# A change to a kernel

A Trainium2 kernel in raw Bass. Each change is traced through the code before it is run; then its result is given, and at the end why.

## The inputs

The reference program's inputs, by name, type and shape:

~~~text
x: float32 [2, 256, 64, 64]
L0_conv_gamma: float32 [256]
L0_conv_beta: float32 [256]
L0_conv_W_in: float32 [1024, 256]
L0_conv_conv_w: float32 [512, 1, 4]
L0_conv_conv_b: float32 [512]
L0_conv_W_xp: float32 [48, 512]
L0_conv_W_dt: float32 [512, 16]
L0_conv_b_dt: float32 [512]
L0_conv_A_log: float32 [512, 16]
L0_conv_D: float32 [512]
L0_conv_W_out: float32 [256, 512]
L0_conv_W1: float32 [1024, 256]
L0_conv_b1: float32 [1024]
L0_conv_W2: float32 [256, 1024]
L0_conv_b2: float32 [256]
L0_ffn_W_gat: float32 [256, 16]
L0_ffn_att_src: float32 [4, 4]
L0_ffn_att_dst: float32 [4, 4]
L0_ffn_b_gat: float32 [16]
L0_ffn_ln_gamma: float32 [16]
L0_ffn_ln_beta: float32 [16]
L0_ffn_W1: float32 [4, 256, 512]
L0_ffn_b1: float32 [4, 512]
L0_ffn_W2: float32 [4, 512, 256]
L0_ffn_b2: float32 [4, 256]
L0_ffn_edge_index: int32 [2, 1048576]
L1_conv_weight: float32 [256, 256, 3, 3]
L1_conv_bias: float32 [256]
L1_conv_mask: float32 [256, 256, 6, 6]
L1_ffn_W_gat: float32 [256, 16]
L1_ffn_att_src: float32 [4, 4]
L1_ffn_att_dst: float32 [4, 4]
L1_ffn_b_gat: float32 [16]
L1_ffn_ln_gamma: float32 [16]
L1_ffn_ln_beta: float32 [16]
L1_ffn_W1: float32 [4, 256, 512]
L1_ffn_b1: float32 [4, 512]
L1_ffn_W2: float32 [4, 512, 256]
L1_ffn_b2: float32 [4, 256]
L1_ffn_edge_index: int32 [2, 1048576]
~~~

## The kernel

This version passes the check below. Parts that the changes do not touch are left out, as marked.

~~~python
from contextlib import ExitStack
import numpy as np
import concourse.bass as bass
from concourse import mybir
F32 = mybir.dt.float32
BF16 = mybir.dt.bfloat16
I32 = mybir.dt.int32
U32 = mybir.dt.uint32
ALU = mybir.AluOpType
ACT = mybir.ActivationFunctionType
AX = mybir.AxisListType
P = 128
B, C, HW = 2, 256, 64
L = HW * HW
M = B * L
KB = C // P
T = 512
# ... lines 18 to 28 left out
    def sb(self, name, shape, dt=F32):
        return self.ctx.enter_context(self.nc.sbuf_tensor(f"{self.name}_{name}", shape, dt))
    def ps(self, name, shape, dt=F32):
        return self.ctx.enter_context(self.nc.psum_tensor(f"{self.name}_{name}", shape, dt))
    def sem(self, name):
        s = self.nc.alloc_semaphore(name=f"{self.name}_{name}")
        self.sems.append(s)
        return s
# ... lines 37 to 64 left out
        sb, ps, sem = ph.sb, ph.ps, ph.sem
# ... lines 66 to 76 left out
        ones_mean, ident = sb("ones_mean", [P, P]), sb("ident", [P, P])
        d_diag = sb("d_diag", [P, HM, P])
        eps, one = sb("eps", [P, 1]), sb("one", [P, 1])
        xt, xc, y2, res = (sb(n, [P, KB, T]) for n in ("xt", "xc", "y2", "res"))
        yn = sb("yn", [P, B, KB, T])
        xm = sb("xm", [P, MB, T + 3])
        sq, ea = xm[:, 0:KB, 0:T], xm[:, :, 0:T]
# ... lines 84 to 93 left out
        bank = ps("bank", [P, 8, T])
        B_BANK, DBU, Y_BANK, TURN = 0, 2, 4, 6
        weights_in, a_exp, consts, dd_s, rows_out = (sem(n) for n in ("weights_in", "a_exp", "consts", "dd", "rows_out"))
        x_in_s, res_in, x_stored, out_free = sem("x_in"), sem("res_in"), sem("x_stored"), sem("out_free")
        mean, cent, sqd, var, lns, rst, nrm, yn_s = (sem(n) for n in ("mean", "cent", "sqd", "var", "lns", "rst", "nrm", "yn"))
# ... lines 99 to 119 left out
                def load(q, i, b):
                    if not is_first(q):
                        sp.wait_ge(cent, q)
                    sp.dma_start(xt[:], x_in[b].rearrange("(k p) t -> p k t", p=P)[:, :, bass.ds(i * T, T)]).then_inc(x_in_s, 16)
# ... lines 124 to 143 left out
                def load_residual(i, b):
                    sp.dma_start(res[:], x_in[b].rearrange("(k p) t -> p k t", p=P)[:, :, bass.ds(i * T, T)]).then_inc(res_in, 16)
# ... lines 146 to 231 left out
                def mean_of(q):
                    pe.wait_ge(x_in_s, 16 * q + 16)
                    if not is_first(q):
                        pe.wait_ge(relu_s, MB * q)
                    if not is_early(q):
                        pe.wait_ge(x1_s, KB * (q - 1))
                    for kb in range(KB):
                        mm = pe.matmul(bank[:, TURN], ones_mean[:], xt[:, kb], start=kb == 0, stop=kb == KB - 1)
                    mm.then_inc(mean, 1)
                def var_of(q):
                    pe.wait_ge(sqd, q + 1)
                    for kb in range(KB):
                        mm = pe.matmul(bank[:, TURN], ones_mean[:], sq[:, kb], start=kb == 0, stop=kb == KB - 1)
                    mm.then_inc(var, 1)
# ... lines 246 to 393 left out
                def square(q):
                    act.wait_ge(cent, q + 1)
                    if not is_first(q):
                        act.wait_ge(dt_s, q)
                    act.activation(sq, xc[:], ACT.Square).then_inc(sqd, 1)
                def root(q):
                    act.wait_ge(var, q + 1)
                    act.activation(bank[:, TURN], bank[:, TURN], ACT.Ln, bias=eps[:], scale=SCALE_BOTH).then_inc(lns, 1)
                    act.wait_ge(lns, q + 1)
                    act.activation(bank[:, TURN], bank[:, TURN], ACT.Exp, scale=-0.5).then_inc(rst, 1)
# ... lines 404 to 537 left out
                def centre(q):
                    dve.wait_ge(mean, q + 1)
                    if not is_first(q):
                        dve.wait_ge(yn_s, KB * q)
                    dve.tensor_tensor(xc[:], xt[:], bcast(bank[:, TURN], KB), ALU.subtract).then_inc(cent, 1)
# ... lines 543 to 618 left out
NB = M // P
HEADS, EXPERTS = 4, 4
HC = HEADS * EXPERTS
# ... lines 622 to 626 left out
SUB = T // P
# ... lines 628 to 640 left out
class Graph:
    def __init__(self, nc, ctx, name):
        def sb(n, shape, dt=F32):
            return ctx.enter_context(nc.sbuf_tensor(f"{name}_{n}", shape, dt))
        self.h = sb("h", [P, NB, TW])
        self.a_dst = sb("a_dst", [P, NB, HEADS])
        self.top = sb("top", [P, HEADS])
        self.last = sb("last", [P, TW])
        self.count = sb("count", [P, NB])
# ... lines 650 to 656 left out
        self.tn = nc.dram_tensor(f"{name}_tn", (B, C, L), F32, kind="Internal").ap()
def rows(ap, n=P):
# ... lines 659 to 662 left out
        sb, ps, sem = ph.sb, ph.ps, ph.sem
        w_gat = sb("w_gat", [P, KB, HC])
        att = sb("att", [P, 2, HC])
        ones_mean, eps = sb("ones_mean", [P, P]), sb("eps", [P, 1])
        xt, xc, sq, tn = (sb(n, [P, B, KB, T]) for n in ("xt", "xc", "sq", "tn"))
        lnv, rstd = sb("lnv", [P, T]), sb("rstd", [P, B, T])
        prod, part_top = sb("prod", [P, 2, SUB, HC]), sb("part_top", [P, HEADS])
# ... lines 670 to 675 left out
        weights_in, consts, free = (sem(n) for n in ("weights_in", "consts", "free"))
        x_loaded, stored = [sem("x_loaded0"), sem("x_loaded1")], [sem("stored0"), sem("stored1")]
        mean, cent, sqd, var, lns, rst, tn_s = (sem(n) for n in ("mean", "cent", "sqd", "var", "lns", "rst", "tn"))
        hp_s, h_s, prod_s, a_s, top_s, all_top, tabled, last_s = (sem(n) for n in ("hp", "h", "prod", "a", "top", "all_top", "tabled", "last"))
# ... lines 680 to 714 left out
                def mean_of(s, i, b):
                    pe.wait_ge(x_loaded[b], 16 * i + 16)
                    pe.wait_ge(cent, s + 1)
                    for kb in range(KB):
                        mm = pe.matmul(mean_b[:, b], ones_mean[:], xt[:, b, kb], start=kb == 0, stop=kb == KB - 1)
                    mm.then_inc(mean, 1)
# ... lines 721 to 746 left out
                def square(s, b):
                    act.wait_ge(cent, s + 3)
                    act.wait_ge(var, s + 1)
                    act.activation(sq[:, b], xc[:, b], ACT.Square).then_inc(sqd, 1)
# ... lines 751 to 768 left out
                def centre(s, b):
                    dve.wait_ge(mean, s + 1)
                    dve.wait_ge(tn_s, s + 1)
                    dve.wait_ge(sqd, s + 1)
                    dve.tensor_tensor(xc[:, b], xt[:, b], bcast(mean_b[:, b], KB), ALU.subtract).then_inc(cent, 1)
# ... lines 774 to 877 left out
     field_s, ff_s, him_s, rows_s, dsts_s, logit_s, lrelu_s, diff_s, weight_s, val_s, lo_s, rhs_s, sum_s, agg_s) = sems
    with ExitStack() as ctx:
        def sb(n, shape, dt=F32):
            return ctx.enter_context(nc.sbuf_tensor(f"{name}_{n}", shape, dt))
# ... lines 882 to 901 left out
        bank = ps("bank", [P, 3, 512])
# ... lines 903 to 1032 left out
        sb, ps, sem = ph.sb, ph.ps, ph.sem
# ... lines 1034 to 1058 left out
        rows_s = [sem("rows0"), sem("rows1")]
# ... lines 1060 to 1062 left out
        weights_in = sem("weights_in")
# ... lines 1064 to 1265 left out
def experts_phase(nc, name, w, g, x_in, x_out):
    with Phase(nc, name) as ph:
        sb, ps, sem = ph.sb, ph.ps, ph.sem
# ... lines 1269 to 1272 left out
        tmp, last_far, a = (sb(n, [P, NB, HC]) for n in ("tmp", "last_far", "a"))
        ahead = sb("ahead", [P, NB, EXPERTS, EXPERTS])
        mu, var, m1 = sb("mu", [P, NB]), sb("var", [P, NB]), sb("m1", [P, NB])
        eps = sb("eps", [P, 1])
        loaded, eps_s, diag, logit_s, lrelu_s, diff_s, exp_s = (
            sem(n) for n in ("loaded", "eps", "diag", "logit", "lrelu", "diff", "exp"))
        shift_s, far_s, last_far_s, own_s, den_s, sum_s, agg_s = (sem(n) for n in ("shift", "farc", "last_far", "own", "den", "sum", "agg"))
# ... lines 1280 to 1291 left out
        tn, xt, xo = (sb(n, [P, 2, KB, T]) for n in ("tn", "xt", "xo"))
# ... lines 1293 to 1298 left out
        consts = sem("consts")
        in_s, stored = [sem("in0"), sem("in1")], [sem("stored0"), sem("stored1")]
        free, gt_s, up_s, hid_s, down_s, bias_s, acc_s, turn_s, out_s = (
            sem(n) for n in ("free", "gt", "up", "hid", "down", "bias", "acc", "turn", "out"))
        E_ = EXPERTS
        with nc.Block() as block:
            @block.sync
            def _(sp):
                for t, n in ((b_gat, "b_gat"), (ln_g, "ln_gamma"), (ln_b, "ln_beta")):
                    sp.dma_start(t[:], rows(w[n])).then_inc(loaded, 16)
                with sp.Fori(0, TI) as i:
                    for b in range(B):
                        s = i * B + b
                        at = bass.ds(i * T, T)
# ... lines 1313 to 1316 left out
            def _(pool):
                pool.memset(ident[:], 0.0).then_inc(consts, 1)
                pool.wait_ge(consts, 1)
                pool.affine_select(out=ident[:], in_=ident[:], compare_op=ALU.not_equal, fill=1.0, base=0,
                                   pattern=[[-1, P]], channel_multiplier=1).then_inc(consts, 1)
# ... lines 1322 to 1334 left out
            def _(pe):
                pe.wait_ge(consts, 2)
                with pe.Fori(0, TI) as i:
                    for b in range(B):
                        s = i * B + b
                        pe.wait_ge(in_s[b], 32 * i + 32)
                        for e in range(E_ + 1):
# ... lines 1342 to 1347 left out
                            if e > 0:
                                pe.wait_ge(hid_s, FEB * (E_ * s + e) + FEB)
                                for sub in range(SUB):
                                    n = SUB * (E_ * s + e - 1) + sub
                                    pe.wait_ge(acc_s, n - 1 + SUB)
                                    half = down[:, sub % 2, 0]
# ... lines 1354 to 1363 left out
            def _(act):
# ... lines 1365 to 1385 left out
            def _(dve):
# ... lines 1387 to 1435 left out
                dve.tensor_tensor(s4[:], s4[:], col(var[:]).to_broadcast([P, NB, EXPERTS]), ALU.mult).then_inc(s4_s, 1)
# ... lines 1437 to 1442 left out
                for k in range(EXPERTS):
                    for j0, j1, op in ((0, k, ALU.is_ge), (k + 1, EXPERTS, ALU.is_gt)):
                        if j1 > j0:
                            dve.tensor_tensor(ahead[:, :, k, j0:j1], s4[:, :, j0:j1], s4[:, :, k:k + 1].to_broadcast([P, NB, j1 - j0]), op).then_inc(ahead_s, 1)
                    if k == 0:
                        dve.wait_ge(max_s, 1)
                        dve.tensor_tensor(e4[:], s4[:], col(m1[:]).to_broadcast([P, NB, EXPERTS]), ALU.subtract).then_inc(less_s, 1)
# ... lines 1450 to 1459 left out
                dve.tensor_tensor(g.gate[:], e4[:], col(m1[:]).to_broadcast([P, NB, EXPERTS]), ALU.mult).then_inc(gate_s, 1)
                dve.wait_ge(gate_s, 1)
                with dve.Fori(0, TI) as i:
                    for b in range(B):
# ... lines 1464 to 1486 left out
                        dve.tensor_tensor(xo[:, b], turned[:], xt[:, b], ALU.add).then_inc(out_s, 1)
TILE_OUT, TILE_IN, KERNEL = 4, 6, 3
NT = HW // TILE_OUT
TP = TILE_IN * TILE_IN
HALF_T = NT // 2
HALF_R = HW // 2
N_T = HALF_T * NT
ROWS = HALF_R + 2
WIDE = HW + 2
def kernel_points_phase(nc, name, w, points):
    with Phase(nc, name) as ph:
        sb, sem = ph.sb, ph.sem
        k9 = sb("k9", [P, KB, KERNEL, KERNEL, C])
        half = sb("half", [P, TILE_IN, KERNEL, C])
        mask = sb("mask", [P, TILE_IN, TILE_IN, C])
        s0, s1 = sb("s0", [P, TILE_IN, C]), sb("s1", [P, TILE_IN, C])
        one = sb("one", [P, 1])
        loaded, mask_in, step, masked = sem("loaded"), [sem(f"mask_in{k}") for k in range(TILE_IN)], sem("step"), sem("masked")
        one_s, kept = sem("one"), sem("kept")
# ... lines 1506 to 1508 left out
        with nc.Block() as block:
            @block.sync
            def _(sp):
                for kb in range(KB):
                    sp.dma_start(k9[:, kb].rearrange("p i j o -> p (i j o)"), k_d[:, kb]).then_inc(loaded, 16)
                for n, (kb, t) in enumerate(chunks):
                    if kb:
                        sp.wait_ge(masked, n - TILE_IN + 1)
                    sp.dma_start(mask[:, t], mask_d[:, kb, t]).then_inc(mask_in[t], 16)
            @block.gpsimd
            def _(pool):
                pool.memset(one[:], 1.0).then_inc(one_s, 1)
            @block.scalar
            def _(act):
                act.wait_ge(one_s, 1)
                for kb, t in chunks:
                    act.wait_ge(mask_in[t], 16 * kb + 16)
                    act.activation(mask[:, t], mask[:, t], ACT.Identity, scale=-1.0, bias=one[:]).then_inc(kept, 1)
            @block.vector
            def _(dve):
                done = [0]
                def then(ins):
                    ins.then_inc(step, 1)
                    done[0] += 1
                    dve.wait_ge(step, done[0])
                def expand(w0, w1, w2, out, n):
# ... lines 1535 to 1538 left out
                    for k, op in ((1, ALU.add), (2, ALU.subtract)):
                        then(dve.tensor_tensor(b, a, w1, op))
                        then(dve.tensor_scalar(out(k), b, -1.0 / 6, None, ALU.mult))
                    then(dve.scalar_tensor_tensor(out=a, in0=w0, scalar=0.25, in1=w2, op0=ALU.mult, op1=ALU.add))
                    for k, f in ((3, 0.5), (4, -0.5)):
                        then(dve.scalar_tensor_tensor(out=b, in0=w1, scalar=f, in1=a, op0=ALU.mult, op1=ALU.add))
                        then(dve.tensor_scalar(out(k), b, 1.0 / 6, None, ALU.mult))
                dve.wait_ge(loaded, 16 * KB)
                for kb in range(KB):
                    expand(k9[:, kb, 0], k9[:, kb, 1], k9[:, kb, 2], lambda t: half[:, t], KERNEL)
                    expand(half[:, :, 0], half[:, :, 1], half[:, :, 2], lambda u: points[:, kb, u], TILE_IN)
                    for t in range(TILE_IN):
                        n = kb * TILE_IN + t
                        dve.wait_ge(kept, n + 1)
                        dve.tensor_tensor(points[:, kb, :, t], points[:, kb, :, t], mask[:, t], ALU.mult).then_inc(masked, 1)
                dve.wait_ge(masked, KB * TILE_IN)
# ... lines 1555 to 1784 stand in the diff
        with nc.sbuf_tensor(f"{name}_near_key", [P, EC + PICKS], F32) as near_key, nc.sbuf_tensor(f"{name}_far_key", [P, EC], F32) as far_key:
            features_phase(nc, f"{name}_features", w, g, x_in, near_key, far_key)
            edges_phase(nc, f"{name}_edges", w, g, near_key, far_key)
            rest_passes(nc, f"{name}_rest", g, near_key, far_key, rest_sems)
        experts_phase(nc, f"{name}_experts", w, g, x_in, x_out)
def build(nc, a, out):
    x1, x2, x3 = (nc.dram_tensor(n, (B, C, L), F32, kind="Internal").ap() for n in ("x1", "x2", "x3"))
    rest_sems = [nc.alloc_semaphore(name=f"rest_{n}") for n in REST_SEMS]
    def layer(prefix):
        return {k[len(prefix):]: v for k, v in a.items() if k.startswith(prefix)}
    mamba_phase(nc, layer("L0_conv_"), a["x"], x1)
    graph_experts(nc, "g0", layer("L0_ffn_"), x1, x2, rest_sems)
    conv = layer("L1_conv_")
    with nc.sbuf_tensor("points", [P, KB, TILE_IN, TILE_IN, C], F32) as points:
        kernel_points_phase(nc, "kernels", conv, points)
# ... lines 1800 to 1824 left out
~~~

## The check

Each version is built for the chip and then run in the instruction-level simulator with its race detector on. The run must end, and the outputs must be finite and agree with the reference within bounds. A version can fail by a data race, a semaphore race, a deadlock, NaN or inf, wrong values, a read of memory that it has not written, or a refusal by the build. The simulator fills memory that was never written with NaN and refuses most reads of bytes that still belong to an earlier tile. The race detector takes semaphore waits and drains, with what follows from them, as order. Queue order serves between TensorE's matmuls and transposes, except in the row-tile case below; on another engine it does not order a compute instruction's write after an earlier compute instruction's read, whatever the distance. It also counts as data races, when nothing orders them, two engines on one PSUM bank and 32-partition quadrant, reads included; two matmuls from different row tiles of one tiling mode into one bank and quadrant; and two Pool instructions in which different Q7 cores both read or both write the same 16 partitions, the cores being counted from each operand's start partition. A wait on an engine's compute instruction covers its earlier compute instructions. Most reads of SBUF or PSUM bytes last written under another tensor's name are refused, padding included.

## Change 1, to the kernel above

~~~diff
--- before.py
+++ after.py
@@ -1555,230 +1555,414 @@
 def winograd_phase(nc, name, w, points, x_in, x_out):
     with Phase(nc, name) as ph:
         sb, ps, sem = ph.sb, ph.ps, ph.sem
-        ones_mean, eps, bias = sb("ones_mean", [P, P]), sb("eps", [P, 1]), sb("bias", [P, KB])
-        v = sb("v", [P, KB, ROWS, WIDE])
-        xt, sq = sb("xt", [P, 2, KB, T]), sb("sq", [P, KB, T])
-        r = sb("r", [P, TILE_IN, HALF_T, WIDE])
-        pts = sb("pts", [P, KB, TILE_IN, TILE_IN, N_T])
+        same, other = sb("same", [P, P]), sb("other", [P, P])
+        eps, bias = sb("eps", [P, 1]), sb("bias", [P, KB])
+        PHASE, RUN = TILE_OUT, NT + 1
+        SPAN, G3 = PHASE * RUN - 1, TILE_IN // 2
+        v = sb("v", [P, KB, ROWS, PHASE, RUN])
+        xt, sq, rstd = sb("xt", [P, 2, KB, T]), sb("sq", [P, KB, T]), sb("rstd", [P, 2, T])
+        xt_e, sq_e, rstd_e = sb("xt_e", [P, KB, HW]), sb("sq_e", [P, KB, HW]), sb("rstd_e", [P, HW])
+        r = sb("r", [P, KB, G3, HALF_T, SPAN])
+        pts = sb("pts", [P, TILE_IN, 2, KB, G3, N_T])
         prod = sb("prod", [P, TILE_IN, TILE_IN, N_T])
         s1 = sb("s1", [P, TILE_OUT, TILE_IN, N_T])
-        rstd = s1[:, :, :, :].rearrange("p a u n -> p (a u n)")
-        y = sb("y", [P, HALF_R, HW])
-        res = sb("res", [P, HALF_R * HW])
-        tmp = [sb(f"tmp{k}", [P, TILE_IN * N_T]) for k in range(2)]
+        y, res = sb("y", [P, HALF_R, HW]), sb("res", [P, HALF_R * HW])
+        tmp = sb("tmp", [P, 2 * TILE_OUT * N_T])
+        spare = s1[:].rearrange("p a u n -> p (a u n)")
         bank = ps("bank", [P, 8, T])
-        G4 = 4
-        n_g = TP // G4
-        consts, weights_in, res_in, stored = (sem(n) for n in ("consts", "weights_in", "res_in", "stored"))
-        x_loaded = [sem("x_loaded0"), sem("x_loaded1")]
-        mean, cent, sqd, var, lns, rst, v_s, clean = (sem(n) for n in ("mean", "cent", "sqd", "var", "lns", "rst", "v", "clean"))
-        rows_s, pts_s, prod_s, copied, out_s, step = (sem(n) for n in ("rows", "pts", "prod", "copied", "out", "step"))
-        pieces = [[(0, 8), (8, 8), (16, 8), (24, 8), (32, 1)], [(31, 1), (32, 8), (40, 8), (48, 8), (56, 8)]]
-        NP_ = len(pieces[0])
-        N_PX = sum(n for _, n in pieces[0]) * HW
-        def piece(s, k):
-            row, n = pieces[s % 2][k]
-            at = row + 1 - (s % 2) * HALF_R
-            begin = sum(m for _, m in pieces[s % 2][:k]) * HW
-            return s * NP_ + k, n * HW, slice(at, at + n), slice(begin, begin + n * HW)
+        RING, VAR, CEN = 3, 3, 4
+        N_G = 2 * TILE_IN
+        GN = G3 * N_T
+        consts, weights_in = sem("consts"), sem("weights_in")
+        x_in_s, xe_in, res_in, stored = [sem("x_in0"), sem("x_in1")], sem("xe_in"), sem("res_in"), sem("stored")
+        cen, sqd, var, lns, rst, norm_s = (sem(n) for n in ("cen", "sqd", "var", "lns", "rst", "norm"))
+        cen_e, sqd_e, var_e, lns_e, rst_e, norm_e = (sem(n) for n in ("cen_e", "sqd_e", "var_e", "lns_e", "rst_e", "norm_e"))
+        border_s, rtmp, rows_s, ctmp, pts_s = (sem(n) for n in ("border", "rtmp", "rows", "ctmp", "pts"))
+        prod_s, copied, sum_s, out_s, added = (sem(n) for n in ("prod", "copied", "sum", "out", "added"))
         n_steps = 2 * B
         x_px = x_in.rearrange("b (k p) t -> b p k t", p=P)
         o_px = x_out.rearrange("b (k p) t -> b p k t", p=P)
+        PIECES, PR = 4, T // HW
+        def first_row(s, j):
+            return (s % 2) * HALF_R + j * PR
+        def edge_row(s):
+            return HALF_R if s % 2 == 0 else HALF_R - 1
+        def at_row(s, row):
+            return row + 1 - (s % 2) * HALF_R
+        def phases(px):
+            return px.rearrange("p (r w q) -> p r q w", q=PHASE, w=NT)
+        def copies_until(n, g):
+            return (N_G + 2) * n + g + 1 + (2 if g > 0 else 0)
         with nc.Block() as block:
             @block.sync
             def _(sp):
+                def load_edge(s):
+                    if s:
+                        sp.wait_ge(cen_e, s)
+                    row = edge_row(s)
+                    sp.dma_start(xt_e[:], x_px[s // 2, :, :, row * HW:(row + 1) * HW]).then_inc(xe_in, 16)
+                def load(s, j):
+                    q = PIECES * s + j
+                    if q > 1:
+                        sp.wait_ge(cen, q - 1)
+                    row = first_row(s, j)
+                    sp.dma_start(xt[:, q % 2], x_px[s // 2, :, :, row * HW:(row + PR) * HW]).then_inc(x_in_s[q % 2], 16)
+                def load_residual(s, ob):
+                    n = KB * s + ob
+                    if n:
+                        sp.wait_ge(stored, 16 * n)
+                    sp.dma_start(res[:], x_px[s // 2, :, ob, (s % 2) * HALF_R * HW:(s % 2 + 1) * HALF_R * HW]).then_inc(res_in, 16)
+                load(0, 0)
+                load(0, 1)
+                load_edge(0)
                 with nc.allow_non_contiguous_dma(reason="a short vector"):
                     sp.dma_start(bias[:], w["bias"].rearrange("(k p) -> p k", p=P)).then_inc(weights_in, 16)
-                def load(s):
-                    for k, (row, n) in enumerate(pieces[s % 2]):
-                        q = s * NP_ + k
-                        if q > 1:
-                            sp.wait_ge(cent, q - 1)
-                        sp.dma_start(xt[:, q % 2, :, 0:n * HW], x_px[s // 2, :, :, row * HW:(row + n) * HW]).then_inc(x_loaded[q % 2], 16)
-                load(0)
+                load(0, 2)
+                load(0, 3)
                 for s in range(n_steps):
-                    b, h = s // 2, s % 2
+                    load_residual(s, 0)
                     if s + 1 < n_steps:
-                        load(s + 1)
-                    for ob in range(KB):
-                        if s or ob:
-                            sp.wait_ge(out_s, KB * s + ob)
-                        sp.dma_start(res[:], x_px[b, :, ob, h * HALF_R * HW:(h + 1) * HALF_R * HW]).then_inc(res_in, 16)
+                        load(s + 1, 0)
+                        load(s + 1, 1)
+                        load_edge(s + 1)
+                        load(s + 1, 2)
+                        load(s + 1, 3)
+                    load_residual(s, 1)
             @block.gpsimd
             def _(pool):
-                pool.memset(ones_mean[:], 1.0 / C).then_inc(consts, 1)
+                pool.memset(same[:], -1.0 / C).then_inc(consts, 1)
+                pool.memset(other[:], -1.0 / C).then_inc(consts, 1)
                 pool.memset(eps[:], 1e-6).then_inc(consts, 1)
                 pool.memset(v[:], 0.0).then_inc(consts, 1)
+                pool.wait_ge(consts, 4)
+                pool.affine_select(out=same[:], in_=same[:], compare_op=ALU.not_equal, fill=1.0 - 1.0 / C, base=0,
+                                   pattern=[[-1, P]], channel_multiplier=1).then_inc(consts, 1)
                 for s in range(n_steps):
                     b, h = s // 2, s % 2
                     for ob in range(KB):
-                        pool.wait_ge(out_s, KB * s + ob + 1)
-                        pool.dma_start(o_px[b, :, ob, h * HALF_R * HW:(h + 1) * HALF_R * HW],
-                                       y[:].rearrange("p r c -> p (r c)")).then_inc(stored, 16)
+                        n = KB * s + ob
+                        pool.wait_ge(out_s, 10 * (n + 1))
+                        pool.wait_ge(res_in, 16 * (n + 1))
+                        pool.tensor_tensor(res[:], y[:].rearrange("p r c -> p (r c)"), res[:], ALU.add).then_inc(added, 1)
+                        pool.wait_ge(added, n + 1)
+                        pool.dma_start(o_px[b, :, ob, h * HALF_R * HW:(h + 1) * HALF_R * HW], res[:]).then_inc(stored, 16)
                 pool.wait_ge(stored, 16 * KB * n_steps)
             @block.tensor
             def _(pe):
-                def mean_of(s, k):
-                    q, w_, _, _ = piece(s, k)
-                    pe.wait_ge(x_loaded[q % 2], 16 * (q // 2) + 16)
+                def centre(out, x):
+                    for kb in range(KB):
+                        for k in range(KB):
+                            mm = pe.matmul(phases(out[:, kb]), (same if k == kb else other)[:], phases(x[:, k]), start=k == 0, stop=k == KB - 1)
+                    return mm
+                def minus_square_mean(out, sq_):
+                    for kb in range(KB):
+                        mm = pe.matmul(out, other[:], sq_[:, kb], start=kb == 0, stop=kb == KB - 1)
+                    return mm
+                def centre_of(s, j):
+                    q = PIECES * s + j
+                    pe.wait_ge(x_in_s[q % 2], 16 * (q // 2) + 16)
+                    if q > 1:
+                        pe.wait_ge(norm_s, q - 1)
+                    at = CEN + KB * (q % 2)
+                    centre(bank[:, at:at + KB, :], xt[:, q % 2]).then_inc(cen, 1)
+                def var_of(s, j):
+                    q = PIECES * s + j
+                    pe.wait_ge(sqd, q + 1)
                     if q:
-                        pe.wait_ge(cent, q)
-                    for kb in range(KB):
-                        mm = pe.matmul(bank[:, 6, 0:w_], ones_mean[:], xt[:, q % 2, kb, 0:w_], start=kb == 0, stop=kb == KB - 1)
-                    mm.then_inc(mean, 1)
-                def statistics(s, beside):
-                    mean_of(s, 0)
-                    for k in range(NP_):
-                        q, w_, _, _ = piece(s, k)
-                        beside(2 * k)
-                        if k + 1 < NP_:
-                            mean_of(s, k + 1)
-                        pe.wait_ge(sqd, q + 1)
-                        if q:
-                            pe.wait_ge(lns, q)
-                        for kb in range(KB):
-                            mm = pe.matmul(bank[:, 7, 0:w_], ones_mean[:], sq[:, kb, 0:w_], start=kb == 0, stop=kb == KB - 1)
-                        mm.then_inc(var, 1)
-                        beside(2 * k + 1)
-                def products(s, ob, groups):
-                    pe.wait_ge(pts_s, 12 * KB * (s + 1))
-                    for gr in groups:
-                        c = (s * KB + ob) * n_g + gr
-                        if c >= 6:
-                            pe.wait_ge(copied, c - 5)
-                        for j in range(G4):
-                            u, t = divmod(gr * G4 + j, TILE_IN)
+                        pe.wait_ge(lns, q)
+                    minus_square_mean(bank[:, VAR, :], sq).then_inc(var, 1)
+                def edge_of(s):
+                    pe.wait_ge(xe_in, 16 * (s + 1))
+                    if s:
+                        pe.wait_ge(norm_e, s)
+                    centre(bank[:, 0:KB, GN:GN + HW], xt_e).then_inc(cen_e, 1)
+                def edge_var_of(s):
+                    pe.wait_ge(sqd_e, s + 1)
+                    minus_square_mean(bank[:, 2, GN:GN + HW], sq_e).then_inc(var_e, 1)
+                def products(s, ob, half, us):
+                    pe.wait_ge(pts_s, TILE_IN * (2 * s + half + 1))
+                    n = KB * s + ob
+                    for u in us:
+                        c = N_G * n + half * TILE_IN + u
+                        if c >= RING:
+                            pe.wait_ge(copied, copies_until((c - RING) // N_G, (c - RING) % N_G))
+                        for j in range(G3):
+                            t = half * G3 + j
                             for kb in range(KB):
-                                mm = pe.matmul(bank[:, c % 6, j * N_T:(j + 1) * N_T], points[:, kb, u, t, ob * P:(ob + 1) * P],
-                                               pts[:, kb, u, t], start=kb == 0, stop=kb == KB - 1)
+                                mm = pe.matmul(bank[:, c % RING, j * N_T:(j + 1) * N_T], points[:, kb, u, t, ob * P:(ob + 1) * P],
+                                               pts[:, u, half, kb, j], start=kb == 0, stop=kb == KB - 1)
                         mm.then_inc(prod_s, 1)
-                pe.wait_ge(consts, 3)
-                statistics(0, lambda gr: None)
+                def first_pieces(s):
+                    edge_of(s)
+                    centre_of(s, 0)
+                    centre_of(s, 1)
+                    edge_var_of(s)
+                    var_of(s, 0)
+                    var_of(s, 1)
+                pe.wait_ge(consts, 5)
+                first_pieces(0)
+                centre_of(0, 2)
+                centre_of(0, 3)
+                var_of(0, 2)
+                var_of(0, 3)
                 for s in range(n_steps):
                     if s + 1 < n_steps:
-                        statistics(s + 1, lambda gr: products(s, 0, range(gr, min(gr + 1, n_g))))
+                        first_pieces(s + 1)
+                        products(s, 0, 0, range(0, 3))
+                        centre_of(s + 1, 2)
+                        products(s, 0, 0, range(3, 5))
+                        centre_of(s + 1, 3)
+                        products(s, 0, 0, range(5, 6))
+                        var_of(s + 1, 2)
+                        var_of(s + 1, 3)
                     else:
-                        products(s, 0, range(n_g))
-                    products(s, 1, range(n_g))
+                        products(s, 0, 0, range(6))
+                    products(s, 0, 1, range(6))
+                    products(s, 1, 0, range(6))
+                    products(s, 1, 1, range(6))
             @block.scalar
             def _(act):
-                flat = prod[:].rearrange("p u t n -> p (u t n)")
-                def statistics(s, beside):
-                    if s > 1:
-                        act.wait_ge(out_s, KB * (s - 1))
-                    for k in range(NP_):
-                        q, w_, at, px = piece(s, k)
-                        act.wait_ge(cent, q + 1)
-                        act.activation(sq[:, :, 0:w_].rearrange("p k (r c) -> p k r c", c=HW), v[:, :, at, 1:1 + HW], ACT.Square).then_inc(sqd, 1)
-                        beside(2 * k)
-                        act.wait_ge(var, q + 1)
-                        act.activation(rstd[:, px], bank[:, 7, 0:w_], ACT.Ln, bias=eps[:]).then_inc(lns, 1)
-                        beside(2 * k + 1)
-                    act.wait_ge(lns, NP_ * (s + 1))
-                    act.activation(rstd[:, 0:N_PX], rstd[:, 0:N_PX], ACT.Exp, scale=-0.5).then_inc(rst, 1)
-                def copies(s, ob, groups):
-                    if s or ob:
-                        act.wait_ge(out_s, KB * s + ob)
-                    for gr in groups:
-                        c = (s * KB + ob) * n_g + gr
+                def square(s, j):
+                    q = PIECES * s + j
+                    at = CEN + KB * (q % 2)
+                    act.wait_ge(cen, q + 1)
+                    if q:
+                        act.wait_ge(var, q)
+                    act.activation(sq[:], bank[:, at:at + KB, :], ACT.Square).then_inc(sqd, 1)
+                def log(s, j):
+                    q = PIECES * s + j
+                    act.wait_ge(var, q + 1)
+                    if q > 1:
+                        act.wait_ge(norm_s, q - 1)
+                    act.activation(rstd[:, q % 2], bank[:, VAR, :], ACT.Ln, bias=eps[:], scale=-1.0).then_inc(lns, 1)
+                def root(s, j):
+                    q = PIECES * s + j
+                    act.wait_ge(lns, q + 1)
+                    act.activation(rstd[:, q % 2], rstd[:, q % 2], ACT.Exp, scale=-0.5).then_inc(rst, 1)
+                def edge_square(s):
+                    act.wait_ge(cen_e, s + 1)
+                    if s:
+                        act.wait_ge(var_e, s)
+                    act.activation(sq_e[:], bank[:, 0:KB, GN:GN + HW], ACT.Square).then_inc(sqd_e, 1)
+                def edge_log(s):
+                    act.wait_ge(var_e, s + 1)
+                    if s:
+                        act.wait_ge(norm_e, s)
+                    act.activation(rstd_e[:], bank[:, 2, GN:GN + HW], ACT.Ln, bias=eps[:], scale=-1.0).then_inc(lns_e, 1)
+                def edge_root(s):
+                    act.wait_ge(lns_e, s + 1)
+                    act.activation(rstd_e[:], rstd_e[:], ACT.Exp, scale=-0.5).then_inc(rst_e, 1)
+                def first_pieces(s):
+                    edge_square(s)
+                    square(s, 0)
+                    edge_log(s)
+                    log(s, 0)
+                    square(s, 1)
+                    log(s, 1)
+                    edge_root(s)
+                    root(s, 0)
+                    root(s, 1)
+                def copies(s, ob, half, us):
+                    n = KB * s + ob
+                    if n:
+                        act.wait_ge(sum_s, 10 * n)
+                    for u in us:
+                        c = N_G * n + half * TILE_IN + u
                         act.wait_ge(prod_s, c + 1)
-                        act.copy(flat[:, gr * G4 * N_T:(gr + 1) * G4 * N_T], bank[:, c % 6]).then_inc(copied, 1)
-                act.wait_ge(consts, 3)
-                statistics(0, lambda gr: None)
+                        ready = bank[:, c % RING, 0:GN].rearrange("p (t n) -> p t n", n=N_T)
+                        kept = prod[:, u, half * G3:(half + 1) * G3]
+                        if half == 0 and u == 1:
+                            act.copy(kept[:, 0], ready[:, 0]).then_inc(copied, 1)
+                            act.activation(kept[:, 1], ready[:, 1], ACT.Identity, bias=bias[:, ob:ob + 1]).then_inc(copied, 1)
+                            act.copy(kept[:, 2], ready[:, 2]).then_inc(copied, 1)
+                        else:
+                            act.copy(kept, ready).then_inc(copied, 1)
+                act.wait_ge(consts, 5)
+                act.wait_ge(weights_in, 16)
+                first_pieces(0)
+                square(0, 2)
+                log(0, 2)
+                square(0, 3)
+                log(0, 3)
+                root(0, 2)
+                root(0, 3)
                 for s in range(n_steps):
                     if s + 1 < n_steps:
-                        statistics(s + 1, lambda gr: copies(s, 0, range(gr, min(gr + 1, n_g))))
+                        first_pieces(s + 1)
+                        copies(s, 0, 0, range(0, 3))
+                        square(s + 1, 2)
+                        copies(s, 0, 0, range(3, 6))
+                        log(s + 1, 2)
+                        square(s + 1, 3)
+                        log(s + 1, 3)
+                        root(s + 1, 2)
+                        root(s + 1, 3)
                     else:
-                        copies(s, 0, range(n_g))
-                    copies(s, 1, range(n_g))
+                        copies(s, 0, 0, range(6))
+                    copies(s, 0, 1, range(6))
+                    copies(s, 1, 0, range(6))
+                    copies(s, 1, 1, range(6))
             @block.vector
             def _(dve):
-                dve.wait_ge(consts, 3)
-                dve.wait_ge(weights_in, 16)
-                done = [0]
-                def then(ins):
-                    ins.then_inc(step, 1)
-                    done[0] += 1
-                    dve.wait_ge(step, done[0])
-                def input_points(d, out, a, b, last):
-                    then(dve.scalar_tensor_tensor(out=a, in0=d(2), scalar=-4.0, in1=d(4), op0=ALU.mult, op1=ALU.add))
-                    then(dve.scalar_tensor_tensor(out=b, in0=d(1), scalar=-4.0, in1=d(3), op0=ALU.mult, op1=ALU.add))
-                    dve.tensor_tensor(out(1), a, b, ALU.add).then_inc(last, 1)
-                    dve.tensor_tensor(out(2), a, b, ALU.subtract).then_inc(last, 1)
-                    dve.wait_ge(last, marks[last] + 2)
-                    then(dve.tensor_tensor(a, d(4), d(2), ALU.subtract))
-                    then(dve.tensor_tensor(b, d(3), d(1), ALU.subtract))
-                    dve.scalar_tensor_tensor(out=out(3), in0=b, scalar=2.0, in1=a, op0=ALU.mult, op1=ALU.add).then_inc(last, 1)
-                    dve.scalar_tensor_tensor(out=out(4), in0=b, scalar=-2.0, in1=a, op0=ALU.mult, op1=ALU.add).then_inc(last, 1)
-                    dve.wait_ge(last, marks[last] + 4)
-                    then(dve.scalar_tensor_tensor(out=a, in0=d(2), scalar=-5.0, in1=d(4), op0=ALU.mult, op1=ALU.add))
-                    then(dve.scalar_tensor_tensor(out=b, in0=d(3), scalar=-5.0, in1=d(5), op0=ALU.mult, op1=ALU.add))
-                    dve.scalar_tensor_tensor(out=out(0), in0=d(0), scalar=4.0, in1=a, op0=ALU.mult, op1=ALU.add).then_inc(last, 1)
-                    dve.scalar_tensor_tensor(out=out(5), in0=d(1), scalar=4.0, in1=b, op0=ALU.mult, op1=ALU.add).then_inc(last, 1)
-                    marks[last] += 6
-                    dve.wait_ge(last, marks[last])
-                def output_rows(m, out, a, b):
-                    then(dve.tensor_tensor(a, m(1), m(2), ALU.add))
-                    then(dve.tensor_tensor(b, m(3), m(4), ALU.add))
-                    then(dve.tensor_tensor(out(0), a, b, ALU.add))
-                    then(dve.tensor_tensor(out(0), out(0), m(0), ALU.add))
-                    then(dve.tensor_scalar(b, b, 4.0, None, ALU.mult))
-                    then(dve.tensor_tensor(out(2), a, b, ALU.add))
-                    then(dve.tensor_tensor(a, m(1), m(2), ALU.subtract))
-                    then(dve.tensor_tensor(b, m(3), m(4), ALU.subtract))
-                    then(dve.tensor_scalar(b, b, 2.0, None, ALU.mult))
-                    then(dve.tensor_tensor(out(1), a, b, ALU.add))
-                    then(dve.tensor_tensor(a, a, m(5), ALU.add))
-                    then(dve.tensor_scalar(b, b, 4.0, None, ALU.mult))
-                    then(dve.tensor_tensor(out(3), a, b, ALU.add))
-                marks = {rows_s: 0, pts_s: 0}
-                def norm(s):
-                    h = s % 2
+                count = {s: 0 for s in (border_s, rtmp, rows_s, ctmp, pts_s, sum_s, out_s)}
+                def mark(ins, s):
+                    ins.then_inc(s, 1)
+                    count[s] += 1
+                def wait_all(s):
+                    dve.wait_ge(s, count[s])
+                def normalise(s, j):
+                    q = PIECES * s + j
+                    at, row = CEN + KB * (q % 2), at_row(s, first_row(s, j))
+                    dve.wait_ge(rst, q + 1)
+                    out = v[:, :, row:row + PR, :, 0:NT].rearrange("p k r q w -> p k (r q) w")
+                    centred = bank[:, at:at + KB, :].rearrange("p k (r w) -> p k r w", w=NT)
+                    scale = rstd[:, q % 2].rearrange("p (o r w) -> p o r w", o=1, w=NT).to_broadcast([P, KB, T // NT, NT])
+                    dve.tensor_tensor(out, centred, scale, ALU.mult).then_inc(norm_s, 1)
+                def normalise_edge(s):
+                    row = at_row(s, edge_row(s))
+                    border = 0 if s % 2 == 0 else ROWS - 1
                     if s:
-                        border = 0 if h == 0 else ROWS - 1
-                        then(dve.memset(v[:, :, border, :], 0.0))
-                    for k in range(NP_):
-                        q, w_, at, px = piece(s, k)
-                        dve.wait_ge(mean, q + 1)
-                        dve.wait_ge(x_loaded[q % 2], 16 * (q // 2) + 16)
+                        mark(dve.memset(v[:, :, border], 0.0), border_s)
+                    dve.wait_ge(rst_e, s + 1)
+                    centred = bank[:, 0:KB, GN:GN + HW].rearrange("p k (q w) -> p k q w", w=NT)
+                    scale = rstd_e[:].rearrange("p (o q w) -> p o q w", o=1, w=NT).to_broadcast([P, KB, PHASE, NT])
+                    dve.tensor_tensor(v[:, :, row, :, 0:NT], centred, scale, ALU.mult).then_inc(norm_e, 1)
+                def row_points(s, half):
+                    def d(i):
+                        return v[:, :, i:i + TILE_OUT * (HALF_T - 1) + 1:TILE_OUT].rearrange("p k r q w -> p k r (q w)")[:, :, :, 0:SPAN]
+                    n = KB * HALF_T * SPAN
+                    a, b = (spare[:, k * n:(k + 1) * n].rearrange("p (k r c) -> p k r c", k=KB, c=SPAN) for k in range(2))
+                    def out(t):
+                        return r[:, :, t - half * G3]
+                    if half == 0:
+                        dve.wait_ge(norm_s, PIECES * (s + 1))
+                        dve.wait_ge(norm_e, s + 1)
+                        wait_all(border_s)
+                    wait_all(pts_s)
+                    def scaled(out_, x, f, y_, s):
                         for kb in range(KB):
-                            centred = dve.tensor_tensor(v[:, kb, at, 1:1 + HW], xt[:, q % 2, kb, 0:w_].rearrange("p (r c) -> p r c", c=HW),
-                                                   bank[:, 6, 0:w_].rearrange("p (r c) -> p r c", c=HW), ALU.subtract)
-                            if kb == KB - 1:
-                                centred.then_inc(cent, 1)
-                    dve.wait_ge(cent, NP_ * (s + 1))
-                    dve.wait_ge(rst, s + 1)
-                    top = 1 if h == 0 else 0
-                    inner = v[:, :, top:top + N_PX // HW, 1:1 + HW]
-                    for kb in range(KB):
-                        dve.tensor_tensor(inner[:, kb], inner[:, kb], rstd[:, 0:N_PX].rearrange("p (r c) -> p r c", c=HW), ALU.mult).then_inc(v_s, 1)
-                    dve.wait_ge(v_s, KB * (s + 1))
-                norm(0)
+                            mark(dve.scalar_tensor_tensor(out=out_[:, kb], in0=x[:, kb], scalar=f, in1=y_[:, kb], op0=ALU.mult, op1=ALU.add), s)
+                    if half == 0:
+                        scaled(a, d(2), -4.0, d(4), rtmp)
+                        scaled(b, d(1), -4.0, d(3), rtmp)
+                        wait_all(rtmp)
+                        mark(dve.tensor_tensor(out(1), a, b, ALU.add), rows_s)
+                        mark(dve.tensor_tensor(out(2), a, b, ALU.subtract), rows_s)
+                        wait_all(rows_s)
+                        scaled(a, d(2), -5.0, d(4), rtmp)
+                        wait_all(rtmp)
+                        scaled(out(0), d(0), 4.0, a, rows_s)
+                    else:
+                        mark(dve.tensor_tensor(a, d(4), d(2), ALU.subtract), rtmp)
+                        mark(dve.tensor_tensor(b, d(3), d(1), ALU.subtract), rtmp)
+                        wait_all(rtmp)
+                        scaled(out(3), b, 2.0, a, rows_s)
+                        scaled(out(4), b, -2.0, a, rows_s)
+                        wait_all(rows_s)
+                        scaled(a, d(3), -5.0, d(5), rtmp)
+                        wait_all(rtmp)
+                        scaled(out(5), d(1), 4.0, a, rows_s)
+                def column_points(s, half):
+                    rr = r[:].rearrange("p k t h c -> p (k t h) c")
+                    def d(j):
+                        at = ((PHASE - 1) * RUN - 1, 0, RUN, 2 * RUN)[j % PHASE] + j // PHASE
+                        return rr[:, :, at:at + NT]
+                    def out(u):
+                        return pts[:, u, half].rearrange("p k t (h w) -> p (k t h) w", w=NT)
+                    n = KB * G3 * N_T
+                    a, b, e, f = (spare[:, k * n:(k + 1) * n].rearrange("p (r w) -> p r w", w=NT) for k in range(4))
+                    wait_all(rows_s)
+                    wait_all(pts_s)
+                    wait_all(out_s)
+                    mark(dve.scalar_tensor_tensor(out=a, in0=d(2), scalar=-4.0, in1=d(4), op0=ALU.mult, op1=ALU.add), ctmp)
+                    mark(dve.scalar_tensor_tensor(out=b, in0=d(1), scalar=-4.0, in1=d(3), op0=ALU.mult, op1=ALU.add), ctmp)
+                    mark(dve.tensor_tensor(e, d(4), d(2), ALU.subtract), ctmp)
+                    mark(dve.tensor_tensor(f, d(3), d(1), ALU.subtract), ctmp)
+                    dve.wait_ge(ctmp, count[ctmp] - 2)
+                    mark(dve.tensor_tensor(out(1), a, b, ALU.add), pts_s)
+                    mark(dve.tensor_tensor(out(2), a, b, ALU.subtract), pts_s)
+                    wait_all(ctmp)
+                    mark(dve.scalar_tensor_tensor(out=out(3), in0=f, scalar=2.0, in1=e, op0=ALU.mult, op1=ALU.add), pts_s)
+                    mark(dve.scalar_tensor_tensor(out=out(4), in0=f, scalar=-2.0, in1=e, op0=ALU.mult, op1=ALU.add), pts_s)
+                    dve.wait_ge(pts_s, count[pts_s] - 2)
+                    mark(dve.scalar_tensor_tensor(out=a, in0=d(2), scalar=-5.0, in1=d(4), op0=ALU.mult, op1=ALU.add), ctmp)
+                    mark(dve.scalar_tensor_tensor(out=b, in0=d(3), scalar=-5.0, in1=d(5), op0=ALU.mult, op1=ALU.add), ctmp)
+                    wait_all(ctmp)
+                    mark(dve.scalar_tensor_tensor(out=out(0), in0=d(0), scalar=4.0, in1=a, op0=ALU.mult, op1=ALU.add), pts_s)
+                    mark(dve.scalar_tensor_tensor(out=out(5), in0=d(1), scalar=4.0, in1=b, op0=ALU.mult, op1=ALU.add), pts_s)
+                def sum_rows(s, ob):
+                    diff = tmp[:, 0:TILE_IN * N_T].rearrange("p (u n) -> p u n", n=N_T)
+                    def m(t):
+                        return prod[:, :, t]
+                    def out(p):
+                        return s1[:, p]
+                    dve.wait_ge(copied, copies_until(KB * s + ob, N_G - 1))
+                    wait_all(out_s)
+                    wait_all(rows_s)
+                    wait_all(pts_s)
+                    mark(dve.tensor_tensor(out(1), m(1), m(2), ALU.add), sum_s)
+                    mark(dve.tensor_tensor(out(3), m(3), m(4), ALU.add), sum_s)
+                    mark(dve.tensor_tensor(diff, m(3), m(4), ALU.subtract), sum_s)
+                    dve.wait_ge(sum_s, count[sum_s] - 1)
+                    mark(dve.tensor_tensor(out(0), out(1), out(3), ALU.add), sum_s)
+                    mark(dve.scalar_tensor_tensor(out=out(2), in0=out(3), scalar=4.0, in1=out(1), op0=ALU.mult, op1=ALU.add), sum_s)
+                    wait_all(sum_s)
+                    mark(dve.tensor_tensor(out(1), m(1), m(2), ALU.subtract), sum_s)
+                    mark(dve.tensor_tensor(out(0), out(0), m(0), ALU.add), sum_s)
+                    dve.wait_ge(sum_s, count[sum_s] - 1)
+                    mark(dve.scalar_tensor_tensor(out=out(3), in0=diff, scalar=8.0, in1=out(1), op0=ALU.mult, op1=ALU.add), sum_s)
+                    wait_all(sum_s)
+                    mark(dve.tensor_tensor(out(3), out(3), m(5), ALU.add), sum_s)
+                    mark(dve.scalar_tensor_tensor(out=out(1), in0=diff, scalar=2.0, in1=out(1), op0=ALU.mult, op1=ALU.add), sum_s)
+                def sum_columns(s, ob):
+                    n = TILE_OUT * N_T
+                    a, b = (tmp[:, k * n:(k + 1) * n].rearrange("p (h a c) -> p h a c", a=TILE_OUT, c=NT) for k in range(2))
+                    yv = y[:].rearrange("p (h a) (c q) -> p h a c q", a=TILE_OUT, q=TILE_OUT)
+                    def m(u):
+                        return s1[:, :, u].rearrange("p a (h c) -> p h a c", c=NT)
+                    def out(q):
+                        return yv[:, :, :, :, q]
+                    wait_all(sum_s)
+                    mark(dve.tensor_tensor(a, m(1), m(2), ALU.add), out_s)
+                    mark(dve.tensor_tensor(b, m(3), m(4), ALU.add), out_s)
+                    wait_all(out_s)
+                    mark(dve.tensor_tensor(m(0), a, m(0), ALU.add), out_s)
+                    if s or ob:
+                        dve.wait_ge(added, KB * s + ob)
+                    mark(dve.scalar_tensor_tensor(out=out(2), in0=b, scalar=4.0, in1=a, op0=ALU.mult, op1=ALU.add), out_s)
+                    dve.wait_ge(out_s, count[out_s] - 1)
+                    mark(dve.tensor_tensor(out(0), b, m(0), ALU.add), out_s)
+                    wait_all(out_s)
+                    mark(dve.tensor_tensor(a, m(1), m(2), ALU.subtract), out_s)
+                    mark(dve.tensor_tensor(b, m(3), m(4), ALU.subtract), out_s)
+                    wait_all(out_s)
+                    mark(dve.scalar_tensor_tensor(out=out(1), in0=b, scalar=2.0, in1=a, op0=ALU.mult, op1=ALU.add), out_s)
+                    wait_all(out_s)
+                    mark(dve.tensor_tensor(a, a, m(5), ALU.add), out_s)
+                    wait_all(out_s)
+                    mark(dve.scalar_tensor_tensor(out=out(3), in0=b, scalar=8.0, in1=a, op0=ALU.mult, op1=ALU.add), out_s)
+                dve.wait_ge(consts, 5)
+                normalise_edge(0)
+                for j in range(PIECES):
+                    normalise(0, j)
+                row_points(0, 0)
                 for s in range(n_steps):
-                    for kb in range(KB):
-                        n1, n2 = HALF_T * WIDE, TILE_IN * N_T
-                        ta, tb = (t[:, 0:n1].rearrange("p (r c) -> p r c", c=WIDE) for t in tmp)
-                        input_points(lambda i: v[:, kb, i:i + TILE_OUT * (HALF_T - 1) + 1:TILE_OUT, :], lambda t: r[:, t], ta, tb, rows_s)
-                        ta, tb = (t[:, 0:n2].rearrange("p (r c) -> p r c", c=NT) for t in tmp)
-                        rr = r[:].rearrange("p t h c -> p (t h) c")
-                        pp = pts[:, kb].rearrange("p u t (h c) -> p u (t h) c", c=NT)
-                        input_points(lambda j: rr[:, :, j:j + TILE_OUT * (NT - 1) + 1:TILE_OUT], lambda u: pp[:, u], ta, tb, pts_s)
-                        dve.sem_inc(pts_s, 6)
-                        marks[pts_s] += 6
+                    column_points(s, 0)
+                    row_points(s, 1)
                     if s + 1 < n_steps:
-                        norm(s + 1)
+                        wait_all(rows_s)
+                        normalise_edge(s + 1)
+                        normalise(s + 1, 0)
+                        normalise(s + 1, 1)
+                    column_points(s, 1)
+                    if s + 1 < n_steps:
+                        normalise(s + 1, 2)
+                        normalise(s + 1, 3)
+                        row_points(s + 1, 0)
                     for ob in range(KB):
-                        dve.wait_ge(copied, ((s * KB) + ob + 1) * n_g)
-                        ta, tb = (t[:, 0:TILE_IN * N_T].rearrange("p (u n) -> p u n", n=N_T) for t in tmp)
-                        output_rows(lambda t: prod[:, :, t], lambda p: s1[:, p], ta, tb)
-                        if s or ob:
-                            dve.wait_ge(stored, 16 * (KB * s + ob))
-                        ta, tb = (t[:, 0:TILE_OUT * N_T].rearrange("p (q h c) -> p q h c", q=TILE_OUT, c=NT) for t in tmp)
-                        yv = y[:].rearrange("p (h a) (c q) -> p a h c q", a=TILE_OUT, q=TILE_OUT)
-                        output_rows(lambda u: s1[:, :, u].rearrange("p a (h c) -> p a h c", c=NT), lambda q: yv[:, :, :, :, q], ta, tb)
-                        dve.wait_ge(res_in, 16 * (KB * s + ob) + 16)
-                        dve.scalar_tensor_tensor(out=y[:].rearrange("p r c -> p (r c)"), in0=y[:].rearrange("p r c -> p (r c)"),
-                                                 scalar=bias[:, ob:ob + 1], in1=res[:], op0=ALU.add, op1=ALU.add).then_inc(out_s, 1)
+                        sum_rows(s, ob)
+                        sum_columns(s, ob)
+                wait_all(out_s)
 def graph_experts(nc, name, w, x_in, x_out, rest_sems):
     with ExitStack() as ctx:
         g = Graph(nc, ctx, name)
~~~

### Trace

1. The diff, in order.
- Tensors: `same`, `other`, phase-split `v` [P,2,34,4,17], edge buffers, `r`, `pts`, `rstd`, one `tmp`; `spare` aliases `s1`.
- PSUM: products ring on banks 0..2, `VAR` bank 3, `CEN` banks 4..7, edge statistics in columns 384..447 of banks 0..2.
- Semaphores: about 29, with edge and piece chains kept apart.
- SP: loads of four pieces and one edge row per step.
- Pool: constants, the residual add, the store.
- PE: `centre`, `minus_square_mean`, products in 12 groups per output block.
- ACT: square, log, root, copies, bias folded into one copy.
- DVE: `normalise`, `normalise_edge`, `row_points`, `column_points`, `sum_rows`, `sum_columns`.

2. Space, in bytes per partition. `v` 18496, `xt` 8192, `sq` 4096, `rstd` 4096, edge buffers 1280, `r` 12864, `pts` 36864, `prod` 18432, `s1` 12288, `y` and `res` 16384, `tmp` 4096, `same` and `other` 1024, `eps` and `bias` 12. These total 138124. `points` adds 2*36*256*4 = 73728, giving 211852. The Trainium skill's SBUF page gives about 208 KiB usable, or 212992. It fits by about 1.1 KB; rounding the two small tensors up does not change that. Lines 1800 to 1824 are left out.

3. Counters. `copies_until(n, g)` is 14n+1 at g=0 and 14n+4 at g=1, matching the three increments at `half == 0 and u == 1`. At g=11 it is 14n+14. `sum_rows` marks 3+2+2+1+2 = 10, matching `sum_s, 10 * n`. `sum_columns` marks 2+1+1+1+2+1+1+1 = 10, matching `out_s, 10 * (n + 1)`. `column_points` marks 6, matching `TILE_IN * (2 * s + half + 1)`. All agree.

4. Could the run block? At s=0 PE reaches `centre_of(1, 2)`, q=6, and waits `norm_s` 5. That is `normalise(1, 0)`, which needs `rst` 5 from ACT's `first_pieces(1)`. ACT has no wait on products before it. SP waits `stored` 32 before `load(2, 0)`; the stores need products of s=0, which PE issues before `first_pieces(2)`. No cycle appears.

5. Scratch and `v`. The row halves take 2*1072 elements of the 3072 in `spare`; the column temporaries take 4*768 = 3072 exactly. `wait_all(pts_s)`, `wait_all(rows_s)` and `wait_all(out_s)` separate users. Before `v` is rewritten, `wait_all(rows_s)` follows the last row read, and the `rtmp` waits cover the earlier ones. This closes.

6. Edge writes against old product copies: can `edge_of(2)` write banks 0 and 1 while ACT still copies c=21 and c=22 from them? PE waits `xe_in` 48. SP issues that load after `load_residual(1, 0)`, which waits `stored` 32. The store follows `added` 2, `out_s` 20 and the DVE wait for all copies of n=1. Ordered.

7. Edge reads by ACT against new products. `edge_square(1)` reads banks 0 and 1, `edge_log(1)` reads bank 2. Before products PE runs `var_of(1, 1)`, which waits `sqd` 6. `square(1, 1)` follows both on ACT, so the wait covers them. Closed.

8. Edge reads by DVE against new products. `normalise_edge(1)` reads `bank[:, 0:KB, GN:GN + HW]`, banks 0 and 1. PE at s=0 issues `products(0, 0, 0, range(0, 3))` after `first_pieces(1)`. For c=0 and c=1 the sole wait is `pe.wait_ge(pts_s, 6)`, since `c >= RING` is false. DVE reaches pts_s 6 in `column_points(0, 0)`, then runs `row_points(0, 1)`, and only then `normalise_edge(1)`. Does another PE wait reach it? `edge_of(1)` waits `norm_e` 1, `centre_of(1, 1)` waits `norm_s` 4, and `var_of(1, 1)` waits `sqd` 6 and `lns` 5; all refer to step 0 or to ACT, whose `first_pieces(1)` waits at most `norm_e` 1 and `norm_s` 4. The first wait past the read is `norm_s` 5 in `centre_of(1, 2)`, after those products.

9. The reverse order: does DVE wait for the products before the read? It waits `rst_e` 2, set by `edge_root(1)`, which ACT issues before any copy. No wait on `prod_s` or `copied` stands before `normalise_edge(1)`. So PE writes to columns 0..383 and the DVE read of columns 384..447, on the same banks and all quadrants, are unordered both ways. The ACT copies of c=0 and c=1 are equally unordered with the DVE read. The Trainium skill's PSUM page counts any two engines on one bank and quadrant as a collision, disjoint columns and two reads included. At s=1, c=24 and c=25 repeat this on banks 0 and 1 against `normalise_edge(2)`.

10. Layout. `centre` applies `phases` to both output and moving operand. Both address r*64+w*4+q, so the bank stays in natural pixel order. `normalise` reads runs of 16 as (r q) w and puts column 16q+w into `v[..., q, w]`. `column_points` starts at 50, 0, 17, 34, which needs column 4w+q there. Column 1, for instance, lands at q=0, w=1, where column 4 belongs. The values would be finite and wrong on every schedule, and they show only at the final comparison.

11. Operands: DVE takes one PSUM input in `normalise`; Pool touches SBUF only; `Ln` gets +variance plus eps through `scale=-1.0`. No NaN source appears.

12. Weighing. Two faults stand: the unordered bank 0 and 1 accesses of steps 8 and 9, and the wrong column order of step 10. A missing order is reported by the race detector during the run, before outputs are compared. The forecast is a data race on a PSUM bank, with wrong values as the alternative should that pair go unreported.

Verdict before the run: it fails with a data race (chance of passing: 3 in 100).

### Result

The version failed with a data race.

~~~text
PsumBankConflict: PSUM bank conflict (core 0): DVE READ(winograd_bank) and the earlier PE WRITE(winograd_bank) both use PSUM bank 0, partitions 0-31, and nothing orders them: the earlier instruction is PE instruction #6304 and engine DVE is only synchronized with PE instructions through #6298.
Prior Instruction I-17394 :  PE Matmult out=[dt.float32@winograd_bank_set+256:[[4096, 128], [1, 128]]] in=[dt.float32@winograd_pts_set+640:[[9216, 128], [1, 128]], dt.float32@points_set+9728:[[18432, 128], [1, 128]]] start_tensor_calc=False stop_tensor_calc=True tile_size=(128, 128) tile_position=(0, 0)  update:S[winograd_prod]++1
Current Instruction I-18646 : DVE TensorTensor wait:S[winograd_rst_e]>=2 out=[dt.float32@winograd_v_set:[[4624, 128], [2312, 2], [17, 4], [1, 16]]] in=[dt.float32@winograd_bank_set+384:[[4096, 128], [512, 2], [1, 64]], dt.float32@winograd_rstd_e_set:[[64, 128], [0, 2], [1, 64]]] op=AluOpType.mult  update:S[winograd_norm_e]++1
  F
~~~

## Trying a fix

Steps 8 and 9 found it: `wait:S[winograd_rst_e]>=2` marks `normalise_edge(1)`, whose bank 0 read is unordered with product matmul #6304. PE needs `norm_e` `s + 2` before products. Step 10's column-order slip is mended too: the output view in `centre` becomes `(r q w)`.

~~~diff
--- before.py
+++ after.py
@@ -1653,5 +1653,5 @@
                     for kb in range(KB):
                         for k in range(KB):
-                            mm = pe.matmul(phases(out[:, kb]), (same if k == kb else other)[:], phases(x[:, k]), start=k == 0, stop=k == KB - 1)
+                            mm = pe.matmul(out[:, kb].rearrange("p (r q w) -> p r q w", q=PHASE, w=NT), (same if k == kb else other)[:], phases(x[:, k]), start=k == 0, stop=k == KB - 1)
                     return mm
                 def minus_square_mean(out, sq_):
@@ -1709,4 +1709,5 @@
                     if s + 1 < n_steps:
                         first_pieces(s + 1)
+                        pe.wait_ge(norm_e, s + 2)
                         products(s, 0, 0, range(0, 3))
                         centre_of(s + 1, 2)
~~~

The new wait puts every product write, and through `prod_s` every copy, after the edge read. No cycle arises: `normalise_edge(s + 1)` needs `rst_e` from `first_pieces(s + 1)`, already issued, and DVE's own chains. The output view has the same shape as the moving one and now stores column 4w+q at 16q+w, which `column_points` expects. No space is added. A later ordering gap in code that has not yet run is the main risk. Chance of passing: 84 in 100.

The patched version passed the check.

The run confirms that the two hunks together pass; the patched version was not run on a chip. The wait cures the bank fault. It gives up the overlap of the first products with `row_points(s, 1)` and `normalise_edge(s + 1)`. It also holds back c=2, whose bank 2 that DVE read does not touch. Moving the edge statistics out of the products ring would need more than a change of index, since the ring, `VAR` and `CEN` take all eight banks, and the pieces fill all 512 columns of `VAR` and `CEN`. The output-view hunk was not tested alone.

## Why change 1 failed

The rule that decides the case is in the message and on the Trainium skill's PSUM page: two engines are kept apart by bank and quadrant, so disjoint columns do not help. Before the change the products used banks 0 to 5 through `c % 6`, and the statistics had banks 6 and 7 to themselves, so a product could not meet a DVE read of them.

On a chip the skill page gives `PSUM_COLLISION` and wrong data in the read whenever the two overlap, so harm is possible there.

The trace in hindsight. Step 8 decided it: c=0 and c=1 need only `pts_s` 6, which DVE supplies before its edge read. Step 9 shut the other direction and rightly added the ACT copies. Steps 3, 8 and 9 hold on a recount: 14 copies and 10 marks per output block, and `norm_s` 5 as the first wait past the read.

The first result settles the bank doubt only. The wrong column order of step 10 was not run to a comparison by itself. It follows from the code, since `phases` on both operands leaves natural order. The patched version does not have it, because `centre` now writes through `"p (r q w) -> p r q w"`, and its values agree with the reference. The space total of step 2 leans on left-out lines 1800 to 1824.

To carry over. When small statistics are tucked into unused columns of PSUM banks that a matmul ring also writes, check every engine's reads and writes of them against the ring's matmuls and copies, by bank and quadrant and not by column. The ring wait does not give this order: the first groups skip it, and for later ones, such as c=24, it covers only earlier copies.
